# A change to a kernel

A Trainium2 kernel in raw Bass. Each change is traced through the code before it is run; then its result is given, and at the end why.

## The inputs

From the reference program:

~~~python
kernel_name = 'mk_flamingo_gated_d2_seqx_r8_6de8d7'
~~~

The reference program's inputs, by name, type and shape:

~~~text
x: float32 [16, 128, 256]
ctx_2048: float32 [16, 128, 256]
mask_Bx1x2048_fk1: float32 [16, 1, 256]
g_xattn: float32 [2]
g_ffn: float32 [2]
L0_xattn_time_decay: float32 [256]
L0_xattn_time_first: float32 [256]
L0_ffn_gate_w: float32 [704, 256]
L0_ffn_up_w: float32 [704, 256]
L0_ffn_down_w: float32 [256, 704]
L0_ffn_gate_s: float32 [704]
L0_ffn_up_s: float32 [704]
L0_ffn_down_s: float32 [256]
L1_xattn_Wq: float32 [128, 128]
L1_xattn_bq: float32 [128]
L1_xattn_Wk: float32 [128, 128]
L1_xattn_bk: float32 [128]
L1_xattn_Wv: float32 [128, 128]
L1_xattn_bv: float32 [128]
L1_ffn_Wg: float32 [256, 8]
L1_ffn_W1: float32 [8, 256, 352]
L1_ffn_W3: float32 [8, 256, 352]
L1_ffn_W2: float32 [8, 352, 256]
L1_ffn_sw1: float32 [256, 352]
L1_ffn_sw3: float32 [256, 352]
L1_ffn_sw2: float32 [352, 256]
~~~

## The kernel

This version passes the check below. Parts that the changes do not touch are left out, as marked.

~~~python
from contextlib import ExitStack
import concourse.bass as bass
from concourse import mybir
fp32 = mybir.dt.float32
bf16 = mybir.dt.bfloat16
u32 = mybir.dt.uint32
ALU = mybir.AluOpType
ACT = mybir.ActivationFunctionType
AX = mybir.AxisListType
P = 128
B, C = 16, 256
NG, GB = 4, 4
GT = GB * P
INTER = 704
NI = -(-INTER // P)
HEADS, HD = 16, 8
T = 256
NE, EH = 8, 352
# ... lines 19 to 24 stand in the diff
def width(i, n):
    return min(P, n - i * P)
class Chain:
    def __init__(self, eng, sem, start=0):
        self.eng, self.sem, self.start, self.n = eng, sem, start, 0
    def do(self, ins):
        ins.then_inc(self.sem, 1)
        self.n += 1
        return self.n
    def wait(self, n=None):
        self.eng.wait_ge(self.sem, self.start + (self.n if n is None else n))
def flamingo_kernel(nc, x, ctx, mask, g_xattn, g_ffn, time_decay, time_first, gate_wT, up_wT, down_wT,
# ... lines 37 to 44 stand in the diff
    with ExitStack() as keep:
        def sb(name, shape, dt=fp32, where=keep):
            return where.enter_context(nc.sbuf_tensor(name, shape, dt))
        def sem(name, where=keep):
            return where.enter_context(nc.semaphore(name))
        psum = keep.enter_context(nc.psum_tensor("psum", [P, 8 * 512], fp32))
        bank = [psum[:, i * 512:(i + 1) * 512] for i in range(8)]
        X = sb("X", [P, B, C])
        ident = sb("ident", [P, P])
        tg = sb("tg", [P, 4])
# ... lines 55 to 61 left out
        wsh2 = sb("wsh2", [P, NH, C])
# ... lines 63 to 68 left out
        maskT = sb("maskT", [P, 2, B])
        zeros = sb("zeros", [P, 2 * (C + 1)])
        space_w = sb("space_w", [P, 4 * INTER + NI * C])
        space_a = sb("space_a", [P, 4, 2 * GT])
# ... lines 73 to 79 stand in the diff
        stats4 = sb("stats4", [P, B, 6])
        mv4 = sb("mv4", [P, B, 2])
        veps4 = sb("veps4", [P, B])
        rstd4 = sb("rstd4", [P, B])
# ... lines 84 to 90 left out
        s_alone = {e: sem(f"s_alone_{e}") for e in ("sp", "dve", "pe", "pool")}
        def alone(eng):
            eng.sem_inc(s_alone[{nc.sync: "sp", nc.vector: "dve", nc.tensor: "pe", nc.gpsimd: "pool"}[eng]], 1)
        def layer_norm_stats(ch, src, n, stats=stats, mv=mv, veps=veps):
            for i in range(n):
                last = ch.do(ch.eng.bn_stats(stats[:, i, :], src(i)))
            ch.wait(last)
# ... lines 98 to 100 left out
            ch.wait()
            return ch.eng.tensor_scalar(veps[:, 0:n], mv[:, 0:n, 1], EPS, None, ALU.add)
        def layer_norm_steps(ch, src, dst, n, s_var, s_rstd, nth):
            layer_norm_stats(ch, src, n).then_inc(s_var, 1)
            ch.eng.wait_ge(s_rstd, nth)
            for i in range(n):
                last = ch.eng.tensor_scalar(dst(i), src(i), mv[:, i, 0:1], rstd[:, i:i + 1],
                                            ALU.subtract, ALU.mult)
# ... lines 109 to 112 left out
        def power_step(eng, n, s_var, s_rstd, nth):
            eng.wait_ge(s_var, nth)
            eng.tensor_tensor(rstd[:, 0:n], veps[:, 0:n], neghalf[:, 0:n], ALU.pow).then_inc(s_rstd, 1)
        def dve_statistics(ch, g):
            tiles = range(GB * g, GB * (g + 1))
            for t in tiles:
                ch.do(ch.eng.bn_stats(stats4[:, t, :], X[:, t, :]))
            ch.wait()
            for t in tiles:
                ch.do(ch.eng.bn_aggr(mv4[:, t, :], stats4[:, t, :]))
            ch.wait()
            ch.eng.tensor_scalar(veps4[:, GB * g:GB * (g + 1)], mv4[:, GB * g:GB * (g + 1), 1], EPS, None, ALU.add)\
                .then_inc(m_var, 1)
        def dve_normalise(dve, g):
            dve.wait_ge(m_rstd, g + 1)
            for t in range(GB * g, GB * (g + 1)):
                last = dve.tensor_scalar(Z4[:, t, 0:C], X[:, t, :], mv4[:, t, 0:1], rstd4[:, t:t + 1],
                                         ALU.subtract, ALU.mult)
# ... lines 131 to 135 left out
        def pe_turn4(pe, g, h, to):
# ... lines 137 to 139 left out
            for b in range(GB):
                last = pe.transpose(to[:, b * P:(b + 1) * P], Z4[:, GB * g + b, h * P:(h + 1) * P], ident[:])
            last.then_inc(m_z4T, 1)
        def dve_turn4(dve, g, h, to):
            dve.wait_ge(m_z4T, 2 * g + h + 1)
            dve.tensor_copy(ZT4[:, h, GT * g:GT * (g + 1)], to).then_inc(m_zt, 1)
        with ExitStack() as part:
            wkv = part.enter_context(ExitStack())
            def sbp(name, shape, dt=fp32):
                return sb(name, shape, dt, part)
            def sbw(name, shape, dt=fp32):
                return sb(name, shape, dt, wkv)
            def semp(name):
                return sem(name, part)
# ... lines 154 to 159 left out
            HP = sbp("HP", [P, 8, GT])
            CV = sbw("CV", [P, GB, C])
            dsb = sbw("dsb", [P, C])
# ... lines 163 to 172 left out
            DEC = sbw("DEC", [P, 2, GT])
# ... lines 174 to 177 left out
            Z1 = sbw("Z1", [P, GB, C])
# ... lines 179 to 188 left out
            SA = sbw("SA", [P, 2, GT])
            SB = sbw("SB", [P, 2, GT])
            NUM = sbw("NUM", [P, 2, GT])
            DEN = sbw("DEN", [P, 2, GT])
            Y = sbw("Y", [P, 2, GT])
# ... lines 194 to 198 left out
            s_id = semp("s_id")
            s_act0 = semp("s_act0")
            s_dv0 = semp("s_dv0")
            s_mT = semp("s_mT")
# ... lines 203 to 209 stand in the diff
            s_rstd1 = semp("s_rstd1")
            s_shift1 = semp("s_shift1")
            s_gate = semp("s_gate")
            s_xr = semp("s_xr")
# ... lines 214 to 235 left out
            WB = [bank[4], bank[5]]
            DB = [bank[6], bank[7]]
# ... lines 238 to 267 left out
            def dve_scans(dve, g, h):
                n = 2 * g + h
                flat = lambda t: t[:, h, :, :].rearrange("p b t -> p (b t)")
                dve.tensor_tensor_scan(out=SB[:, h, :], data0=DEC[:, h, :], data1=flat(EA), initial=0.0,
                                       op0=ALU.mult, op1=ALU.add).then_inc(s_scan, 1)
                dve.wait_ge(s_pab, 2 * n + 1)
                dve.tensor_tensor_scan(out=SA[:, h, :], data0=DEC[:, h, :], data1=flat(PA), initial=0.0,
                                       op0=ALU.mult, op1=ALU.add).then_inc(s_scan, 1)
            def pool_sums(pool, g, h):
                n = 2 * g + h
                flat = lambda t: t[:, h, :, :].rearrange("p b t -> p (b t)")
                pool.wait_ge(s_scan, 2 * n + 1)
                pool.tensor_tensor(DEN[:, h, :], SB[:, h, :], flat(EB), ALU.add).then_inc(s_den, 1)
                pool.wait_ge(s_scan, 2 * n + 2)
                pool.tensor_tensor(NUM[:, h, :], SA[:, h, :], flat(PB), ALU.add).then_inc(s_num, 1)
# ... lines 283 to 300 left out
            def dve_x1(dve, g):
                for k in range(2):
                    dve.wait_ge(s_yT, 2 * g + k + 1)
                    xs = X[:, bass.ds(GB * g + 2 * k, 2), :].rearrange("p b c -> p (b c)")
                    dve.scalar_tensor_tensor(out=xs, in0=WB[k][:, :], scalar=tg[:, 0:1], in1=xs,
                                             op0=ALU.mult, op1=ALU.add).then_inc(s_x1, 1)
# ... lines 307 to 329 left out
            def act_z1(act, g):
                act.wait_ge(s_shift1, g)
                act.wait_ge(s_kT, 2 * g)
                for i in range(GB):
                    last = act.activation(Z1[:, i, :], xt_tile(g)(i), ACT.Identity, bias=shift1[:, i:i + 1],
                                          scale=rstd1[:, i:i + 1])
# ... lines 336 to 342 left out
            def pe_z2T(pe, g):
                pe.wait_ge(s_z2, g + 1)
                pe.wait_ge(s_h, 1 + NI * g)
                for h in range(2):
                    for b in range(GB):
                        last = pe.transpose(bank[h][:, b * P:(b + 1) * P], Z2[:, b, h * P:(h + 1) * P], ident[:])
                    last.then_inc(s_z2T, 1)
            def act_zt(act, g):
                for h in range(2):
                    act.wait_ge(s_z2T, 2 * g + h + 1)
                    act.activation(ZT[:, h, :], bank[h][:, :], ACT.Copy).then_inc(s_zt, 1)
            HALF_I = INTER - (NI - 1) * P
            HALF_T = GT // 2
            def pe_gu(pe, g, i, sides=(0, 1)):
                for side in sides:
# ... lines 358 to 361 left out
                    to, w = bank[2 * (i % 2) + side], (gw, uw)[side]
# ... lines 363 to 370 left out
            def columns(i):
                return slice(0, HALF_T if i == NI - 1 else GT)
            def act_tanh(act, g, i):
                n = columns(i)
                act.wait_ge(s_gate, NI * g + i + 1)
                act.activation(TH[:, i % 2, n], bank[2 * (i % 2)][:, n], ACT.Tanh, scale=hgs[:, i:i + 1]).then_inc(s_th, 1)
            def dve_h1(dve, ch, g, i):
                n = columns(i)
                dve.wait_ge(s_th, NI * g + i + 1)
                ch.do(dve.scalar_tensor_tensor(out=H1[:, i % 2, n], in0=TH[:, i % 2, n], scalar=1.0,
                                               in1=bank[2 * (i % 2)][:, n], op0=ALU.add, op1=ALU.mult))
            def dve_h(dve, ch, g, i):
# ... lines 383 to 386 left out
                ch.wait()
                dve.scalar_tensor_tensor(out=HP[:, i, n], in0=H1[:, i % 2, n], scalar=hgu[:, i:i + 1],
                                         in1=bank[2 * (i % 2) + 1][:, n], op0=ALU.mult,
                                         op1=ALU.mult).then_inc(s_h, 1)
            def pe_down(pe, g, j, DB, between=None):
# ... lines 392 to 395 left out
                to = [DB[f][:, j * C:(j + 1) * C] for f in range(2)]
# ... lines 397 to 409 left out
            def dve_x2(dve, g, DB, ks=(0, 1)):
                for k in ks:
                    dve.wait_ge(s_dn, 1 + 2 * g + k + 1)
# ... lines 413 to 419 stand in the diff
                    for primed_sem in at_one:
                        sp.sem_inc(primed_sem, 1)
                    def load_x(g, landed=s_x):
                        sp.dma_start(X[:, bass.ds(GB * g, GB), :], xt[:, bass.ds(GB * g, GB), :]).then_inc(landed, 16)
                    def load_ctx(g):
                        sp.dma_start(CV[:, :, :], ct[:, bass.ds(GB * g, GB), :]).then_inc(s_c, 16)
# ... lines 426 to 433 left out
                    assert len(small) == N_SMALL
# ... lines 435 to 451 left out
                    for dst, src in ((wk[:], wkT), (wv[:], wvT),
                                     (wgt[:, :, 0:NE], Wg.rearrange("(h p) e -> p h e", p=P)),
# ... lines 454 to 458 left out
                    with sp.Fori(2, NG) as g:
# ... lines 460 to 464 left out
                    def same(row, n):
                        return row.unsqueeze(1).broadcast_to([B, n * HEADS, T])
                    def each(part, r):
                        return same(mparts[:, part, r, :], 1)
                    nil = zeros[0:B, 0:T // 2].bitcast(bf16)
# ... lines 470 to 473 left out
                            (mask_rows(1, 0, 1), each(2, 0)), (mask_rows(1, 1, 2), each(2, 1)), (mask_rows(1, 2, 3), each(2, 2)),
                            (mask_rows(1, 3, 4), each(2, 0)), (mask_rows(1, 4, 5), each(2, 1)),
                            (mask_rows(1, 5, 6), each(2, 0)), (mask_rows(1, 6, 12), same(onesb[:, :], 6))]
# ... lines 477 to 490 stand in the diff
                    act.activation(tg[:], gates[:], ACT.Tanh).then_inc(s_act0, 1)
                    act.activation(tdx[:], td[:], ACT.Exp).then_inc(s_act0, 1)
                    act.wait_ge(s_act0, 2)
                    act.activation(decay[:], tdx[:], ACT.Exp, scale=-1.0).then_inc(s_act0, 1)
# ... lines 495 to 512 left out
                    with act.Fori(0, NG - 2) as g:
# ... lines 514 to 517 left out
                def _(pool):
# ... lines 519 to 525 left out
                    pool.memset(zeros[:], 0.0).then_inc(s_pool0, 1)
# ... lines 527 to 529 left out
                    pool.affine_select(out=ident[:], in_=ident[:], compare_op=ALU.not_equal, fill=1.0, base=0,
                                       pattern=[[-1, P]], channel_multiplier=1).then_inc(s_id, 1)
# ... lines 532 to 550 left out
                    with pool.Fori(0, NG - 2) as g:
# ... lines 552 to 554 left out
                def _(pe):
                    pe.wait_ge(s_id, 1)
                    pe.wait_ge(s_mask, 16)
                    for h in range(2):
                        last = pe.transpose(bank[7][:, h * B:(h + 1) * B], mrow[:, h * P:(h + 1) * P], ident[0:B, 0:B])
# ... lines 560 to 584 left out
                def _(dve):
# ... lines 586 to 591 left out
                    def mask_part(r):
                        ch.wait()
# ... lines 594 to 598 left out
                        ch.wait()
                        ch.do(dve.tensor_tensor(mtmp[:, :, :], mtmp[:, :, :], mparts[:, :, r, :], ALU.subtract))
                    mask_part(0)
                    dve.wait_ge(s_ld, 16 * N_SMALL)
# ... lines 603 to 612 left out
                    ch.wait()
# ... lines 614 to 626 left out
                    dve.tensor_copy(maskT[:, :, :].rearrange("p h b -> p (h b)"), bank[7][:, 0:2 * B]).then_inc(s_mT2, 1)
# ... lines 628 to 632 left out
                    before = ch.n
# ... lines 634 to 660 left out
            with ExitStack() as att:
                def sbp(name, shape, dt=fp32):
                    return sb(name, shape, dt, att)
                def semp(name):
                    return sem(name, att)
# ... lines 666 to 816 left out
                def dve_stats(dve, ch, b, step):
                    if step == 0:
                        ch.do(dve.bn_stats(stats[:, 0, :], xb(b)))
                    elif step == 1:
                        ch.wait()
                        alone(dve)
                        ch.do(dve.bn_aggr(mv[:, 0, :], stats[:, 0, :]))
                    else:
                        ch.wait()
                        dve.tensor_scalar(veps[:, 0:1], mv[:, 0:1, 1], EPS, None, ALU.add).then_inc(a_var, 1)
                LN_COUNT = lambda b: 1 if isinstance(b, int) and b < GB else b - 2
                def dve_z3(dve, b):
# ... lines 829 to 832 left out
                    dve.tensor_scalar(Z3[:], xb(b), mv[:, n, 0:1], rstd[:, n:n + 1], ALU.subtract, ALU.mult).then_inc(a_z3, 1)
                def dve_vf(dve, b):
# ... lines 835 to 837 left out
                    dve.tensor_tensor(VF[:, :, :], MISC[:, 0:T].rearrange("p (s c) -> p s c", s=2),
                                      bvb[:, :].unsqueeze(1).broadcast_to([P, 2, P]), ALU.add).then_inc(a_vf, 1)
                def dve_reduce(dve, g, k, n, SBK=SBK):
# ... lines 841 to 844 left out
                    dve.tensor_reduce(MX[:, par, head_of(n), :], SBK[n % 2][:, :].rearrange("p (a s) -> p a s", a=2),
                                      axis=AX.X, op=ALU.max).then_inc(a_red, 1)
# ... lines 847 to 855 left out
                def dve_factors(dve, ch, b):
                    ch.wait()
                    rd = RD[:, :, :, :].rearrange("p t j i -> p t (j i)")
                    ch.do(dve.tensor_tensor(rd, rd, maskG[:, :, bass.ds(b, 1)].broadcast_to([P, 2, HEADS]), ALU.mult))
                def dve_y(dve, ch, b):
                    ch.wait()
# ... lines 862 to 871 left out
                def dve_x3(dve, b):
                    dve.wait_ge(a_yo, b + 1)
                    dve.tensor_tensor(xb(b), xb(b), MISC[:, 0:T], ALU.add).then_inc(a_x3, 1)
# ... lines 875 to 884 left out
                def act_part(act, b, r):
# ... lines 886 to 891 left out
                    act.activation(part_of(r), QK2, ACT.Copy).then_inc(a_part, 1)
                def act_nm(act, b):
# ... lines 894 to 896 left out
                    act.activation(NM[:], MISC[0:2 * HEADS, 0:P], ACT.Copy, scale=-1.0).then_inc(a_nm, 1)
# ... lines 898 to 904 left out
                def act_av(act, b):
                    act.wait_ge(a_pv, 8 * b + 8)
                    act.activation(AV[:, :, :].rearrange("p a t -> p (a t)"), PVB[:, :], ACT.Copy).then_inc(a_av, 1)
                def pool_masked(pool, g, k):
                    pool.wait_ge(a_qk, 2 * (GB * g + k) + 2)
                    pool.wait_ge(a_cx[k], 32 * (g + 1))
                    pool.tensor_tensor(QK2, QK2, MB[:, k, :].unsqueeze(1).broadcast_to([P, 2, T]), ALU.mult).then_inc(a_masked, 1)
                def pool_rest(pool, b, r):
                    pool.wait_ge(a_part, 2 * b + r + 1)
                    pool.tensor_tensor(QK2 if r == 0 else part_of(2), QK2, part_of(r), ALU.subtract).then_inc(a_rest, 1)
# ... lines 915 to 927 left out
                def pool_np(pool, pch, b):
# ... lines 929 to 932 left out
                    for r in range(2):
                        if r > 0:
                            pch.wait()
                        pch.do(pool.tensor_tensor(NP[:, r, :], NM[:], nil, ALU.add))
                        pch.wait()
# ... lines 938 to 943 left out
                def sp_ctx(sp, g, k):
                    sp.dma_start(CX[:, k, :], ctx[bass.ds(GB * g + k, 1), :, :].rearrange("b p c -> (b p) c")).then_inc(a_cx[k], 16)
                    sp.dma_start(MB[:, k, :], mask[bass.ds(GB * g + k, 1), :].broadcast_to([P, T])).then_inc(a_cx[k], 16)
# ... lines 947 to 984 left out
                def turns(eng, slot, ch, sem_, per_batch):
# ... lines 986 to 989 left out
                    group = lambda g: Chain(eng, sem_, after + per_batch * GB * (g - 1)) if ch else None
# ... lines 991 to 1005 left out
                with nc.Block() as block:
# ... lines 1007 to 1072 left out
                    def _(pool):
                        pch = Chain(pool, a_pool)
                        power_step(pool, GB, a_var, a_rstd, 1)
                        for b in range(AHEAD_V):
# ... lines 1077 to 1079 left out
                            if b == 0:
                                pch.do(pool.memset(VP[:, :, :, :, :], 0.0))
                                pch.wait()
# ... lines 1083 to 1086 left out
                                pch.wait()
# ... lines 1088 to 1193 left out
                    def _(dve):
# ... lines 1195 to 1199 left out
                        dve.tensor_scalar(maskG[:, :, :], maskT[:, :, :], tg[:, 1:2], None, ALU.mult).then_inc(a_mg, 1)
# ... lines 1201 to 1250 left out
        with ExitStack() as part:
            def sbp(name, shape, dt=fp32):
                return sb(name, shape, dt, part)
            def semp(name):
                return sem(name, part)
# ... lines 1256 to 1259 left out
            LT = sbp("LT", [P, GT])
            L = sbp("L", [P, B, NE])
            LX = sbp("LX", [P, B, NE])
            mxl = sbp("mxl", [P, B])
            sml = sbp("sml", [P, B])
            gate = sbp("gate", [P, B])
# ... lines 1266 to 1272 stand in the diff
            OHB = sbp("OHB", [P, NE, B], bf16)
            tri = sbp("tri", [P, P], bf16)
            ones = sbp("ones", [P, P], bf16)
            carry = sbp("carry", [P, NE, B])
            INC = sbp("INC", [P, NE, B])
            TOT = sbp("TOT", [P, NE, B])
            POS = sbp("POS", [P, NE, B])
            pos = sbp("pos", [P, B])
            keepm = sbp("keepm", [P, B])
            flat = sbp("flat", [P, B])
            flat_u = sbp("flat_u", [P, B], u32)
            TH = sbp("THs", [P, NH, GT])
            H1 = sbp("H1s", [P, NH, GT])
            HS = sbp("HS", [P, NH, GT])
# ... lines 1287 to 1298 stand in the diff
            m_lt = semp("m_lt")
            m_lb = semp("m_lb")
            m_lx = semp("m_lx")
# ... lines 1302 to 1307 stand in the diff
            m_th = semp("m_th")
            m_h = semp("m_h")
            m_dn = primed("m_dn")
            m_xs = primed("m_xs")
            e_w = [semp(f"e_w{s}") for s in range(2)]
            e_xd = [semp(f"e_xd{s}") for s in range(2)]
            e_xT = semp("e_xT")
            e_xt = semp("e_xt")
            e_gu = semp("e_gu")
            e_th = semp("e_th")
            e_h = semp("e_h")
# ... lines 1319 to 1328 stand in the diff
                @block.sync
                def _(sp):
                    for primed_sem in at_one:
                        sp.sem_inc(primed_sem, 1)
                    def load_w13(e, s):
                        for dst, src in ((WE1[:, s, :, :], W1), (WE3[:, s, :, :], W3)):
                            sp.dma_start(dst, src[bass.ds(e, 1), :, :].rearrange("e (h p) i -> p (e h) i", p=P))\
                              .then_inc(e_w[s], 16)
                    def load_w2(e, s):
                        sp.dma_start(WE2[:, s, 0:2, :], W2[bass.ds(e, 1), 0:2 * P, :]
                                     .rearrange("e (i p) c -> p (e i) c", p=P)).then_inc(e_w[s], 16)
                        sp.dma_start(WE2[0:EH - 2 * P, s, 2, :], W2[bass.ds(e, 1), 2 * P:EH, :]
                                     .rearrange("e p c -> (e p) c")).then_inc(e_w[s], 16)
                    def load_tokens(e, s):
                        sp.dma_start(XD[:, s, :, :], dispatched[bass.ds(CAP * e, CAP), :]
                                     .rearrange("(a p) c -> p a c", p=P)).then_inc(e_xd[s], 16)
                    for s in range(2):
                        load_w13(s, s)
                        load_w2(s, s)
# ... lines 1348 to 1406 stand in the diff
                        m = width(i, EH)
                        act.wait_ge(m_gu, NH * g + i + 1)
                        if not first:
                            act.wait_ge(m_h, NH * (g - 1) + i + 1)
                        act.activation(TH[0:m, i, :], bank[2 * i][0:m, :], ACT.Tanh, scale=0.5).then_inc(m_th, 1)
# ... lines 1412 to 1414 left out
                    act.activation(LT[:], bank[6], ACT.Copy).then_inc(m_lt, 1)
# ... lines 1416 to 1418 left out
                    with act.Fori(1, NG) as g:
                        for i in range(NH):
                            tanh_shared(g, i)
                    def turn_tokens(e, s):
                        act.wait_ge(e_xT, e + 1)
                        act.activation(XT[:, s, :, :].rearrange("p h t -> p (h t)"), bank[4], ACT.Copy).then_inc(e_xt, 1)
                    def tanh_expert(e, i, first=False):
                        m = width(i, EH)
                        act.wait_ge(e_gu, NH * e + i + 1)
# ... lines 1428 to 1456 stand in the diff
                        m = width(i, EH)
                        if not first and side == 0:
                            pe.wait_ge(m_h, NH * (g - 1) + i + 1)
                        for h in range(2):
                            last = pe.matmul(bank[2 * i + side][0:m, :], (wsh1, wsh3)[side][:, h, i * P:i * P + m],
                                             ZT4[:, h, bass.ds(GT * g, GT)], start=(h == 0), stop=(h == 1))
                        if side == 1:
                            last.then_inc(m_gu, 1)
                    def down_shared(g):
                        pe.wait_ge(m_xs, 1 + 2 * g)
                        for k in range(2):
                            for b in range(2):
                                t = 2 * k + b
                                for i in range(NH):
                                    if t == 0 and i in (0, NH - 1):
                                        pe.wait_ge(m_h, NH * g + (NH - 1 if i == 0 else NH))
                                    m = width(i, EH)
                                    last = pe.matmul(bank[6 + k][:, b * C:(b + 1) * C], HS[0:m, i, t * P:(t + 1) * P],
                                                     wsh2[0:m, i, :], start=(i == 0), stop=(i == NH - 1))
# ... lines 1476 to 1478 left out
                    for h in range(2):
                        pe_turn4(pe, NG - 1, h, bank[6 + h])
# ... lines 1481 to 1483 left out
                    for h in range(2):
                        for g in range(NG):
                            last = pe.matmul(bank[6][32 * g:32 * g + 32, :], wgt[:, h, :], ZT4[:, h, GT * g:GT * (g + 1)],
# ... lines 1487 to 1490 left out
                    for b in range(GB):
                        last = pe.transpose(bank[7][:, b * P:(b + 1) * P], LT[:, b * P:(b + 1) * P], ident[:])
# ... lines 1493 to 1495 left out
                    pe.wait_ge(m_pool, 9)
                    pe.matmul(bank[6][:, 0:NE * B], tri[:], flat2(OHB), start=True, stop=True)
                    pe.matmul(bank[6][:, NE * B:2 * NE * B], ones[:], flat2(OHB), start=True, stop=True).then_inc(m_cum, 1)
# ... lines 1499 to 1505 stand in the diff
                                gu_shared(g + 1, i, side)
                    down_shared(NG - 1)
                    def turn_tokens(e2, s):
                        e = 2 * e2 + s
                        pe.wait_ge(e_xd[s], 16 * (e2 + 1))
                        if not isinstance(e, int) or e > 0:
                            pe.wait_ge(e_xt, e)
                        for h in range(2):
                            for a in range(2):
                                last = pe.transpose(bank[4][:, h * CAP + a * P:h * CAP + (a + 1) * P],
                                                    XD[:, s, a, h * P:(h + 1) * P], ident[:])
                        last.then_inc(e_xT, 1)
                    def gu_expert(e2, s, i, first=False):
                        e = 2 * e2 + s
                        m = width(i, EH)
                        if i == 0:
                            pe.wait_ge(e_xt, e + 1)
                            pe.wait_ge(e_w[s], 64 * (e2 + 1))
                        if not first:
                            pe.wait_ge(e_h, NH * (e - 1) + i + 1)
                        for w, lo in ((WE1, 0), (WE3, CAP)):
                            for h in range(2):
                                last = pe.matmul(bank[i][0:m, lo:lo + CAP], w[:, s, h, i * P:i * P + m],
# ... lines 1529 to 1543 stand in the diff
                    turn_tokens(0, 1)
                    pe.wait_ge(m_xs, 1 + 2 * NG)
                    def step(e2, s, last=False):
                        e = 2 * e2 + s
                        ahead = (e2 + (s + 1) // 2, (s + 1) % 2)
                        gu_expert(*ahead, 0)
                        down_expert(e, s)
                        gu_expert(*ahead, 1)
                        if not last:
                            turn_tokens(e2 + 1, s)
                        gu_expert(*ahead, 2)
                    with pe.Fori(0, NE // 2 - 1) as e2:
                        for s in range(2):
                            step(e2, s)
                    step(NE // 2 - 1, 0, last=True)
                    down_expert(NE - 1, 1)
                @block.vector
                def _(dve):
                    ch = Chain(dve, m_dve)
                    def hidden_shared(ch, g, i):
                        m = width(i, EH)
                        dve.wait_ge(m_th, NH * g + i + 1)
                        ch.do(dve.scalar_tensor_tensor(out=H1[0:m, i, :], in0=TH[0:m, i, :], scalar=1.0,
                                                       in1=bank[2 * i][0:m, :], op0=ALU.add, op1=ALU.mult))
                        ch.wait()
                        dve.scalar_tensor_tensor(out=HS[0:m, i, :], in0=H1[0:m, i, :], scalar=0.5,
                                                 in1=bank[2 * i + 1][0:m, :], op0=ALU.mult, op1=ALU.mult).then_inc(m_h, 1)
                    dve_statistics(Chain(dve, m_ln, (NG - 1) * 2 * GB), NG - 1)
                    dve_normalise(dve, NG - 1)
                    hidden_shared(ch, 0, 0)
                    for h in range(2):
# ... lines 1575 to 1581 stand in the diff
                                          bank[7].rearrange("p (b g c) -> p b g c", b=GB, g=NG)[:, :, :, 0:NE]))
                    ch.wait()
                    ch.do(dve.tensor_reduce(mxl[:], L[:], axis=AX.X, op=ALU.max))
                    ch.wait()
                    dve.tensor_tensor(LX[:], L[:], over_e(mxl), ALU.subtract).then_inc(m_lx, 1)
                    ch.do(dve.tensor_tensor(key[:], L[:], over_e(mxl), ALU.is_equal))
                    ch.wait()
                    dve.wait_ge(m_pool, 9)
                    ch.do(dve.tensor_tensor(key[:], key[:], revf[:], ALU.mult))
                    ch.wait()
                    ch.do(dve.tensor_reduce(kmax[:], key[:], axis=AX.X, op=ALU.max))
                    ch.wait()
                    ch.do(dve.tensor_tensor(OH[:], key[:], over_e(kmax), ALU.is_equal))
                    ch.wait()
                    dve.tensor_copy(OHB[:].rearrange("p e b -> p b e"), OH[:]).then_inc(m_oh, 1)
                    dve.wait_ge(m_ex, 1)
                    ch.do(dve.tensor_reduce(sml[:], LX[:], axis=AX.X, op=ALU.add))
                    ch.wait()
                    ch.do(dve.reciprocal(gate[:], sml[:]))
                    dve.wait_ge(m_cum, 1)
                    ch.do(dve.tensor_copy(flat2(TOT), bank[6][:, NE * B:2 * NE * B]))
                    ch.wait()
                    ch.do(dve.tensor_tensor_scan(out=flat2(INC), data0=flat2(carry), data1=flat2(TOT), initial=0.0,
                                                 op0=ALU.mult, op1=ALU.add))
                    ch.wait()
                    ch.do(dve.tensor_tensor(flat2(POS), flat2(INC), flat2(TOT), ALU.subtract))
# ... lines 1608 to 1639 stand in the diff
                        add_shared(g)
                        for i in range(NH):
                            hidden_shared(ch, g + 1, i)
                    add_shared(NG - 1)
                    before += NH * (NG - 1)
                    def hidden_expert(ch, e, i):
                        m = width(i, EH)
                        dve.wait_ge(e_th, NH * e + i + 1)
# ... lines 1648 to 1671 stand in the diff
    from concourse import mybir as _mybir
    from concourse.bass_utils import run_bass_kernel_spmd as _run
    a = {k: _np.asarray(v) for k, v in inputs.items()}
# ... lines 1675 to 1690 left out
    for name, v in laid.items():
        arrays[f"in_{name}"] = _np.ascontiguousarray(v)
        args.append(nc.dram_tensor(f"in_{name}", v.shape, _mybir.dt.from_np(v.dtype), kind="ExternalInput").ap())
    args.append(nc.dram_tensor("out_x", (B, P, C), fp32, kind="ExternalOutput").ap())
# ... lines 1695 to 1697 left out
~~~

## The check

Each version is built for the chip and then run in the instruction-level simulator with its race detector on. The run must end, and the outputs must be finite and agree with the reference within bounds. A version can fail by a data race, a semaphore race, a deadlock, NaN or inf, wrong values, a read of memory that it has not written, or a refusal by the build. The simulator fills memory that was never written with NaN and refuses most reads of bytes that still belong to an earlier tile.

## Change 1, to the kernel above

~~~diff
--- before.py
+++ after.py
@@ -19,6 +19,7 @@
 NH = -(-EH // P)
 CAP = B * P // NE
 SLOTS = NE * CAP
+ROW = C + 2
 NEG = 1000000.0
 EPS = 1e-5
 STACK = 60
@@ -37,8 +38,8 @@
                     gate_s, up_s, down_s, wqT, bq, wkT, bk, wvT, bv, Wg, W1, W3, W2, sw1, sw3, sw2, out):
     stack_scr = nc.dram_tensor("stack_scr", [B, 2, STACK * HEADS, T], bf16).ap()
     max_scr = nc.dram_tensor("max_scr", [2, 3, 2 * HEADS, P], bf16).ap()
-    dispatched = nc.dram_tensor("dispatched", [SLOTS + B * P, C + 1], fp32).ap()
-    combined = nc.dram_tensor("combined", [1 + B * P, C], fp32).ap()
+    dispatched = nc.dram_tensor("dispatched", [SLOTS, ROW], fp32).ap()
+    out_rows = out.rearrange("b p c -> (b p) c")
     xt = x.rearrange("b p c -> p b c")
     ct = ctx.rearrange("b p c -> p b c")
     ot = out.rearrange("b p c -> p b c")
@@ -73,7 +74,7 @@
         gw = space_w[:, 0:2 * INTER].rearrange("p (h i) -> p h i", h=2)
         uw = space_w[:, 2 * INTER:4 * INTER].rearrange("p (h i) -> p h i", h=2)
         dw = space_w[:, 4 * INTER:].rearrange("p (i c) -> p i c", c=C)
-        Z4 = space_w[:, 0:B * (C + 1)].rearrange("p (b c) -> p b c", c=C + 1)
+        Z4 = space_w[:, 0:B * ROW].rearrange("p (b c) -> p b c", c=ROW)
         Z2 = space_a[:, 0, :].rearrange("p (b c) -> p b c", b=GB)
         ZT, TH, H1 = (space_a[:, i, :].rearrange("p (h t) -> p h t", h=2) for i in (1, 2, 3))
         ZT4 = space_a[:, :, :].rearrange("p a t -> p (a t)").rearrange("p (h t) -> p h t", h=2)
@@ -203,7 +204,6 @@
             s_mT2 = semp("s_mT2")
             s_mask = semp("s_mask")
             s_mp = semp("s_mp")
-            s_zero = semp("s_zero")
             s_mst = semp("s_mst")
             s_dvech = semp("s_dvech")
             s_var1 = semp("s_var1")
@@ -413,7 +413,7 @@
                     xs = X[:, bass.ds(GB * g + 2 * k, 2), :].rearrange("p b c -> p (b c)")
                     dve.scalar_tensor_tensor(out=xs, in0=DB[k][:, :], scalar=tg[:, 2:3], in1=xs,
                                              op0=ALU.mult, op1=ALU.add).then_inc(s_x2, 1)
-            N_SMALL, N_ROWS, N_ZERO = 15, 14, SLOTS // P // 2
+            N_SMALL, N_ROWS = 15, 14
             with nc.Block() as block:
                 @block.sync
                 def _(sp):
@@ -477,14 +477,7 @@
                     assert len(rows) == N_ROWS
                     for dst, src in rows:
                         sp.dma_start(dst, src).then_inc(s_mst, 16)
-                    dz = dispatched[0:SLOTS, :].rearrange("(p a b) c -> a p (b c)", p=P, b=2)
-                    for a in range(N_ZERO):
-                        sp.dma_start(dz[a], zeros[:, :]).then_inc(s_zero, 16)
-                    cz = combined[1:, :].rearrange("(p a b) c -> a p (b c)", p=P, b=2)
-                    for a in range(N_ZERO):
-                        sp.dma_start(cz[a], zeros[:, 0:2 * C]).then_inc(s_zero, 16)
                     sp.wait_ge(s_mst, 16 * N_ROWS)
-                    sp.wait_ge(s_zero, 2 * 16 * N_ZERO)
                 @block.scalar
                 def _(act):
                     act.wait_ge(s_ld, 16 * N_SMALL)
@@ -1266,7 +1259,12 @@
             rev = sbp("rev", [P, B, NE], mybir.dt.int32)
             revf = sbp("revf", [P, B, NE])
             tok = sbp("tok", [P, B], mybir.dt.int32)
-            tokf = sbp("tokf", [P, B])
+            cnt = sbp("cnt", [P, NE])
+            room = sbp("room", [P, NE])
+            upto = sbp("upto", [P, NE])
+            over = sbp("over", [P, NE, B])
+            nth = sbp("nth", [P, B])
+            spill = sbp("spill", [P, B])
             key = sbp("key", [P, B, NE])
             kmax = sbp("kmax", [P, B])
             OH = sbp("OH", [P, B, NE])
@@ -1287,12 +1285,12 @@
             WE1 = sbp("WE1", [P, 2, 2, EH])
             WE3 = sbp("WE3", [P, 2, 2, EH])
             WE2 = sbp("WE2", [P, 2, NH, C])
-            XD = sbp("XD", [P, 2, 2, C + 1])
-            to_u = sbp("to_u", [P, 2, 2], u32)
+            XD = sbp("XD", [P, 2, 2, ROW])
+            to_u = sbp("to_u", [P, NE, 2], u32)
+            to_g = sbp("to_g", [P, NE, 2])
             XT = sbp("XT", [P, 2, 2, CAP])
             HE = sbp("HE", [P, NH, CAP])
             OE = sbp("OE", [P, 2, 2, C])
-            GT_ = sbp("GT_", [P, B, C])
             m_pool = semp("m_pool")
             m_dve = semp("m_dve")
             m_lg = semp("m_lg")
@@ -1302,6 +1300,7 @@
             m_ex = semp("m_ex")
             m_oh = semp("m_oh")
             m_cum = semp("m_cum")
+            m_pos = semp("m_pos")
             m_flat = semp("m_flat")
             m_scat = semp("m_scat")
             m_gu = semp("m_gu")
@@ -1319,10 +1318,7 @@
             e_dn = primed("e_dn")
             e_oe = primed("e_oe")
             e_sc = [semp(f"e_sc{s}") for s in range(2)]
-            e_done = semp("e_done")
             m_id = semp("m_id")
-            m_gath = [semp(f"m_gath{g}") for g in range(NG)]
-            m_out = semp("m_out")
             m_stored = semp("m_stored")
             flat2 = lambda t: t[:, :, :].rearrange("p a b -> p (a b)")
             with nc.Block() as block:
@@ -1348,59 +1344,52 @@
                     sp.wait_ge(m_scat, 16 * B)
                     for s in range(2):
                         load_tokens(s, s)
+                    for g in range(NG):
+                        sp.wait_ge(m_xs, 1 + 2 * (g + 1))
+                        sp.dma_start(ot[:, GB * g:GB * (g + 1), :], X[:, GB * g:GB * (g + 1), :]).then_inc(m_stored, 16)
                     with sp.Fori(0, NE // 2 - 1) as e2:
                         for s in range(2):
                             e = 2 * e2 + s
                             sp.wait_ge(e_xT, e + 1)
                             alone(sp)
-                            sp.wait_ge(m_id, 1 + e + 1)
+                            sp.wait_ge(m_id, 2 * (e + 1))
                             alone(sp)
                             load_tokens(e + 2, s)
                             sp.wait_ge(e_gu, NH * e + NH)
                             alone(sp)
                             load_w13(e + 2, s)
-                            sp.wait_ge(e_dn, 1 + e + 1)
+                            sp.wait_ge(e_dn, 1 + 2 * (e + 1))
                             alone(sp)
                             load_w2(e + 2, s)
                     for s in range(2):
                         sp.wait_ge(e_sc[s], 2 * 16 * (NE // 2))
-                    for g in range(NG):
-                        sp.dma_start(GT_[:, GB * g:GB * (g + 1), :],
-                                     combined[1 + GT * g:1 + GT * (g + 1), :].rearrange("(b p) c -> p b c", p=P))\
-                          .then_inc(m_gath[g], 16)
-                    for g in range(NG):
-                        sp.wait_ge(m_out, GB * g + GB)
-                        sp.dma_start(ot[:, GB * g:GB * (g + 1), :], X[:, GB * g:GB * (g + 1), :]).then_inc(m_stored, 16)
                     sp.wait_ge(m_stored, 16 * NG)
                 @block.gpsimd
                 def _(pool):
-                    pool.sem_inc(e_done, 2)
                     pool.memset(ones[:], 1.0).then_inc(m_pool, 1)
                     pool.memset(tri[:], 1.0).then_inc(m_pool, 1)
                     pool.memset(carry[:, :, 0:1], 0.0).then_inc(m_pool, 1)
                     pool.memset(carry[:, :, 1:B], 1.0).then_inc(m_pool, 1)
                     pool.iota(rev[:], pattern=[[0, B], [-1, NE]], base=NE, channel_multiplier=0).then_inc(m_pool, 1)
-                    pool.iota(tok[:], pattern=[[P, B]], base=SLOTS, channel_multiplier=1).then_inc(m_pool, 1)
+                    pool.iota(tok[:], pattern=[[P, B]], base=0, channel_multiplier=1).then_inc(m_pool, 1)
                     pool.wait_ge(m_pool, 6)
                     pool.tensor_copy(revf[:], rev[:]).then_inc(m_pool, 1)
-                    pool.tensor_copy(tokf[:], tok[:]).then_inc(m_pool, 1)
+                    pool.tensor_copy(Z4[:, :, C], tok[:]).then_inc(m_pool, 1)
                     pool.affine_select(out=tri[:], in_=tri[:], compare_op=ALU.is_gt, fill=0.0, base=0,
                                        pattern=[[1, P]], channel_multiplier=-1).then_inc(m_pool, 1)
                     pool_power4(pool, NG - 1)
-                    pool.wait_ge(m_flat, 1)
-                    pool.wait_ge(m_id, 1)
+                    pool.wait_ge(m_flat, 2)
                     for t in range(B):
                         pool.indirect_dma_start(out=dispatched, out_offset=bass.IndirectOffsetOnAxis(ap=flat_u[:, t:t + 1], axis=0),
                                                 in_=Z4[:, t, :], in_offset=None).then_inc(m_scat, 16)
-                    with pool.Fori(0, NE // 2) as e2:
-                        for s in range(2):
-                            pool.wait_ge(e_oe, 1 + 2 * e2 + s + 1)
+                    pool.wait_ge(m_stored, 16 * NG)
+                    for e in range(NE):
+                        s = e % 2
+                        for a in range(2):
+                            pool.wait_ge(e_oe, 1 + 2 * e + a + 1)
                             alone(pool)
-                            for a in range(2):
-                                pool.indirect_dma_start(out=combined, out_offset=bass.IndirectOffsetOnAxis(ap=to_u[:, s, a:a + 1], axis=0),
-                                                        in_=OE[:, s, a, :], in_offset=None).then_inc(e_sc[s], 16)
-                            pool.wait_ge(e_sc[s], 2 * 16 * (e2 + 1))
-                            pool.sem_inc(e_done, 1)
+                            pool.indirect_dma_start(out=out_rows, out_offset=bass.IndirectOffsetOnAxis(ap=to_u[:, e, a:a + 1], axis=0),
+                                                    in_=OE[:, s, a, :], in_offset=None, compute_op=ALU.add).then_inc(e_sc[s], 16)
                 @block.scalar
                 def _(act):
                     def tanh_shared(g, i, first=False):
@@ -1428,29 +1417,28 @@
                         if not first:
                             act.wait_ge(e_h, NH * (e - 1) + i + 1)
                         act.activation(TH[0:m, i, 0:CAP], bank[i][0:m, 0:CAP], ACT.Tanh, scale=0.5).then_inc(e_th, 1)
-                    def result(e2, s):
-                        e = 2 * e2 + s
-                        act.wait_ge(e_dn, 1 + e + 1)
-                        act.wait_ge(e_done, e + 1)
-                        act.activation(OE[:, s, :, :].rearrange("p a c -> p (a c)"), bank[6], ACT.Copy).then_inc(e_oe, 1)
+                    def result(e):
+                        s = e % 2
+                        act.wait_ge(m_id, 2 * (e + 1))
+                        if e >= 2:
+                            act.wait_ge(e_sc[s], 2 * 16 * (e // 2))
+                        for a in range(2):
+                            act.wait_ge(e_dn, 1 + 2 * e + a + 1)
+                            act.activation(OE[:, s, a, :], bank[6 + a][:, 0:C], ACT.Copy,
+                                           scale=to_g[:, e, a:a + 1]).then_inc(e_oe, 1)
                     act.wait_ge(m_h, NH * NG)
                     turn_tokens(0, 0)
                     for i in range(NH):
                         tanh_expert(0, i, first=True)
                     turn_tokens(1, 1)
-                    def step(e2, s, last=False):
-                        e = 2 * e2 + s
+                    for e in range(NE - 1):
                         tanh_expert(e + 1, 0)
-                        result(e2, s)
+                        result(e)
                         tanh_expert(e + 1, 1)
-                        if not last:
-                            turn_tokens(e + 2, s)
+                        if e + 2 < NE:
+                            turn_tokens(e + 2, e % 2)
                         tanh_expert(e + 1, 2)
-                    with act.Fori(0, NE // 2 - 1) as e2:
-                        for s in range(2):
-                            step(e2, s)
-                    step(NE // 2 - 1, 0, last=True)
-                    result(NE // 2 - 1, 1)
+                    result(NE - 1)
                 @block.tensor
                 def _(pe):
                     def gu_shared(g, i, side, first=False):
@@ -1499,7 +1487,7 @@
                     with pe.Fori(0, NG - 1) as g:
                         for side in range(2):
                             gu_shared(g + 1, 0, side)
-                        pe.wait_ge(m_flat, 1)
+                        pe.wait_ge(m_pos, 1)
                         down_shared(g)
                         for i in range(1, NH):
                             for side in range(2):
@@ -1529,15 +1517,15 @@
                                                  XT[:, s, h, :], start=(h == 0), stop=(h == 1))
                         last.then_inc(e_gu, 1)
                     def down_expert(e, s):
-                        pe.wait_ge(e_oe, 1 + e)
+                        pe.wait_ge(e_oe, 1 + 2 * e)
                         for a in range(2):
                             for i in range(NH):
                                 if a == 0 and i in (0, NH - 1):
                                     pe.wait_ge(e_h, NH * e + (NH - 1 if i == 0 else NH))
                                 m = width(i, EH)
-                                last = pe.matmul(bank[6][:, a * C:(a + 1) * C], HE[0:m, i, a * P:(a + 1) * P],
+                                last = pe.matmul(bank[6 + a][:, 0:C], HE[0:m, i, a * P:(a + 1) * P],
                                                  WE2[0:m, s, i, :], start=(i == 0), stop=(i == NH - 1))
-                        last.then_inc(e_dn, 1)
+                            last.then_inc(e_dn, 1)
                     turn_tokens(0, 0)
                     for i in range(NH):
                         gu_expert(0, 0, i, first=True)
@@ -1575,7 +1563,6 @@
                         dve_turn4(dve, NG - 1, h, bank[6 + h])
                     hidden_shared(ch, 0, 1)
                     dve.wait_ge(m_pool, 9)
-                    dve.tensor_scalar(Z4[:, :, C], tokf[:], float(1 - SLOTS), None, ALU.add).then_inc(m_id, 1)
                     over_e = lambda v: v[:, :].unsqueeze(2).broadcast_to([P, B, NE])
                     dve.wait_ge(m_lb, 1)
                     ch.do(dve.tensor_copy(L[:, :, :].rearrange("p (g b) e -> p b g e", g=NG),
@@ -1608,32 +1595,52 @@
                     ch.wait()
                     ch.do(dve.tensor_tensor(flat2(POS), flat2(POS), bank[6][:, 0:NE * B], ALU.add))
                     ch.wait()
+                    dve.sem_inc(m_pos, 1)
+                    hidden_shared(ch, 0, 2)
                     ch.do(dve.tensor_tensor(key[:], OH[:], POS[:].rearrange("p e b -> p b e"), ALU.mult))
                     ch.wait()
                     ch.do(dve.tensor_reduce(pos[:], key[:], axis=AX.X, op=ALU.add))
                     ch.wait()
                     ch.do(dve.tensor_scalar(keepm[:], pos[:], float(CAP), None, ALU.is_lt))
+                    ch.do(dve.tensor_scalar(cnt[:], INC[:, :, B - 1], float(CAP), None, ALU.min))
+                    ch.do(dve.tensor_scalar(over[:, :, :], POS[:, :, :], float(CAP), 0.0, ALU.subtract, ALU.max))
+                    ch.wait()
+                    ch.do(dve.tensor_scalar(room[:], cnt[:], -1.0, float(CAP), ALU.mult, ALU.add))
+                    ch.do(dve.tensor_reduce(nth[:], over[:, :, :].rearrange("p e b -> p b e"), axis=AX.X, op=ALU.add))
+                    ch.wait()
+                    ch.do(dve.tensor_tensor_scan(out=upto[:], data0=carry[:, 0, 1:1 + NE], data1=room[:], initial=0.0,
+                                                 op0=ALU.mult, op1=ALU.add))
+                    ch.wait()
+                    ch.do(dve.tensor_tensor(upto[:], upto[:], room[:], ALU.subtract))
+                    ch.wait()
+                    by_e = lambda v: v[:, :].unsqueeze(1).broadcast_to([P, B, NE])
+                    ch.do(dve.tensor_tensor(key[:], by_e(upto), over_e(nth), ALU.is_le))
+                    ch.wait()
+                    ch.do(dve.tensor_tensor(key[:], key[:], by_e(cnt), ALU.mult))
+                    ch.wait()
+                    ch.do(dve.tensor_reduce(spill[:], key[:], axis=AX.X, op=ALU.add))
+                    ch.wait()
+                    ch.do(dve.tensor_tensor(spill[:], spill[:], nth[:], ALU.add))
                     ch.do(dve.tensor_scalar(flat[:], kmax[:], -float(CAP), float(SLOTS), ALU.mult, ALU.add))
                     ch.wait()
                     ch.do(dve.tensor_tensor(flat[:], flat[:], pos[:], ALU.add))
                     ch.wait()
-                    ch.do(dve.tensor_tensor(flat[:], flat[:], tokf[:], ALU.subtract))
+                    ch.do(dve.tensor_tensor(flat[:], flat[:], spill[:], ALU.subtract))
                     ch.wait()
                     ch.do(dve.tensor_tensor(flat[:], flat[:], keepm[:], ALU.mult))
                     ch.wait()
-                    ch.do(dve.tensor_tensor(flat[:], flat[:], tokf[:], ALU.add))
+                    ch.do(dve.tensor_tensor(flat[:], flat[:], spill[:], ALU.add))
                     ch.wait()
                     dve.tensor_copy(flat_u[:], flat[:]).then_inc(m_flat, 1)
                     ch.do(dve.tensor_tensor(gate[:], gate[:], keepm[:], ALU.mult))
                     ch.wait()
-                    dve.tensor_scalar(gate[:], gate[:], tg[:, 3:4], None, ALU.mult).then_inc(m_flat, 1)
+                    dve.tensor_scalar(Z4[:, :, C + 1], gate[:], tg[:, 3:4], None, ALU.mult).then_inc(m_flat, 1)
                     def add_shared(g):
                         for k in range(2):
                             dve.wait_ge(m_dn, 1 + 2 * g + k + 1)
                             xs = X[:, bass.ds(GB * g + 2 * k, 2), :].rearrange("p b c -> p (b c)")
                             dve.scalar_tensor_tensor(out=xs, in0=bank[6 + k], scalar=tg[:, 3:4], in1=xs,
                                                      op0=ALU.mult, op1=ALU.add).then_inc(m_xs, 1)
-                    hidden_shared(ch, 0, 2)
                     before = ch.n
                     with dve.Fori(0, NG - 1) as g:
                         ch = Chain(dve, m_dve, before + NH * g)
@@ -1648,24 +1655,18 @@
                         ch.do(dve.scalar_tensor_tensor(out=H1[0:m, i, 0:CAP], in0=TH[0:m, i, 0:CAP], scalar=1.0,
                                                        in1=bank[i][0:m, 0:CAP], op0=ALU.add, op1=ALU.mult))
                         if i == 0:
-                            dve.wait_ge(e_dn, 1 + e)
+                            dve.wait_ge(e_dn, 1 + 2 * e)
                         ch.wait()
                         dve.scalar_tensor_tensor(out=HE[0:m, i, :], in0=H1[0:m, i, 0:CAP], scalar=0.5,
                                                  in1=bank[i][0:m, CAP:2 * CAP], op0=ALU.mult, op1=ALU.mult).then_inc(e_h, 1)
-                    with dve.Fori(0, NE // 2) as e2:
-                        ch = Chain(dve, m_dve, before + 2 * NH * e2)
-                        for s in range(2):
-                            dve.wait_ge(e_xd[s], 16 * (e2 + 1))
-                            dve.wait_ge(e_done, 2 * e2 + s + 1)
-                            dve.tensor_copy(to_u[:, s, :], XD[:, s, :, C]).then_inc(m_id, 1)
-                            for i in range(NH):
-                                hidden_expert(ch, 2 * e2 + s, i)
-                    dve.wait_ge(m_xs, 1 + 2 * NG)
-                    dve.wait_ge(m_flat, 2)
-                    for t in range(B):
-                        dve.wait_ge(m_gath[t // GB], 16)
-                        dve.scalar_tensor_tensor(out=X[:, t, :], in0=GT_[:, t, :], scalar=gate[:, t:t + 1], in1=X[:, t, :],
-                                                 op0=ALU.mult, op1=ALU.add).then_inc(m_out, 1)
+                    ch = Chain(dve, m_dve, before)
+                    for e in range(NE):
+                        s = e % 2
+                        dve.wait_ge(e_xd[s], 16 * (e // 2 + 1))
+                        dve.tensor_copy(to_u[:, e, :], XD[:, s, :, C]).then_inc(m_id, 1)
+                        dve.tensor_copy(to_g[:, e, :], XD[:, s, :, C + 1]).then_inc(m_id, 1)
+                        for i in range(NH):
+                            hidden_expert(ch, e, i)
 def kernel(**inputs):
     import numpy as _np
     import concourse.bacc as _bacc
~~~

### Trace

1. The diff, in order.
   - `ROW = C + 2` = 258. `dispatched` becomes [2048, 258], `combined` goes, and `out_rows` views `out` as [2048, 256].
   - `Z4` gets stride 258.
   - `s_zero`, its zeroing DMAs and its wait go.
   - `tokf` and `GT_` go. `cnt`, `room`, `upto`, `over`, `nth`, `spill` and `to_g` arrive. `to_u` is indexed per expert.
   - `m_pos` arrives. `e_done`, `m_gath` and `m_out` go.
   - SP stores X to `out` before its expert loop.
   - Pool scatters with `compute_op=ALU.add`.
   - ACT unrolls and scales by `to_g`.
   - PE puts the two halves in banks 6 and 7 and counts `e_dn` twice per expert.
   - DVE moves `hidden_shared(ch, 0, 2)`, computes spill slots, writes the gate to column C+1 and unrolls its expert loop.

2. Space. `Z4` needs 16*258 = 4128 columns, and `space_w` has 4*704 + 6*256 = 4352. It fits. `GT_` frees 16 KiB per partition, far more than the new small tiles take. Any other view of columns 4112..4127 would be in lines left out.

3. Without zeroing, is every `dispatched` row written before `load_tokens`? A kept token goes to e*256 + pos. `over` = max(POS - 256, 0) counts the tokens of an expert already spilled before this token, so `nth` is this token's zero-based rank among spilled tokens. `cnt` = min(total, 256) and `room` = 256 - cnt. The scan uses `carry[:, 0, 1:9]`, eight ones since B = 16, and subtracting `room` makes `upto` exclusive.
   - Example: cnt = 256, 200, 256..., room = 0, 56, 0..., upto = 0, 0, 56.... For nth = 5, experts 0 and 1 satisfy `upto <= nth`; spill = 456 + 5 = 461 = 256 + 200 + 5, the sixth free slot of expert 1.
   - In general the sum of cnt[0..e] plus nth equals e*256 + cnt[e] + (nth - upto[e]).
   - There are 2048 tokens and 2048 slots, so the map is a permutation. `pool.wait_ge(m_flat, 2)` and `sp.wait_ge(m_scat, 16 * B)` order the writes before the reads.

4. Same-engine hazards in the new DVE chain. `cnt` and `over` are waited on before `room` and `nth`; `room` before the scan; `upto` before the subtract; both before `is_le`. `spill += nth` and the first `flat` share one wait. `key` is rewritten only after its reduce to `pos` was waited on. Each dependent pair has `ch.wait()` between it, which the Trainium skill's VectorE page demands even on one engine.

5. Does `m_pos` release bank 6 too early? `dve.sem_inc(m_pos, 1)` is a sequencer instruction and proves no completion by itself. The `ch.wait()` directly above it waits for the POS add, the last reader of bank 6; the TOT copy and the `L` copy of bank 7 were waited on earlier. PE may then overwrite banks 6 and 7.

6. Does the earlier `hidden_shared(ch, 0, 2)` block? It waits `m_th` >= 3, which needs gu_shared(0, 2). That call is in lines left out, but the PE loop starts at gu_shared(1, 0), so it precedes the loop. `down_shared(0)` waits `m_h` 2 then 3, both supplied without `m_flat`. `before = ch.n` is taken after the call, so the chain count holds.

7. Z4 side columns. Pool writes column C from `tok` after `m_pool` >= 6; increments total 4 + 2 + 2 + 1 = 9, and DVE waits 9. DVE normalises only 0:C, so the bytes are disjoint. The old `m_id` wait is replaced by `m_flat` 2, whose second increment is the column C+1 write itself; the pool copy reaches Pool through DVE's wait of 9. Index 0..2047 is exact in fp32. The gate is zero for a spilled token, so its row adds 0.

8. X store. SP waits `m_xs` >= 3, 5, 7, 9 for groups 0..3; `add_shared` adds two per group to the primed 1. No printed line writes X afterwards. These waits depend on no expert work, so stalling SP there closes no cycle. Pool waits `m_stored` 64, all four DMAs, before it accumulates. The DMA page warns that an accumulate loses writes landing between its read and write; the plain stores have landed by then.

9. Accumulates against each other. The 16 scatters are issued without waits between them, and queue order would not order completion. Do they share bytes? Each token occupies one slot, so indices are unique within and across DMAs; no row is touched twice. The old code already left the two `combined` scatters of one expert unordered. Whether the detector treats an accumulating scatter as touching all of `out` cannot be told here, and that remains a risk. Accumulation on the gpsimd queue is the form the DMA page permits.

10. Expert counters, PE and ACT.
    - e=0: `down_expert` waits `e_oe` 1; `e_dn` reaches 2 then 3; ACT waits 2 then 3 and raises `e_oe` to 2, 3.
    - e=3: PE waits 7, reached after results 0..2; ACT waits `e_dn` 8, 9.
    - e=7: PE waits 15; ACT waits 16, 17.
    - ACT reads bank 6 while PE fills bank 7, which are different banks. Bank 7's former reader is covered by `pe.wait_ge(m_xs, 1 + 2 * NG)`.
    - DVE waits `e_dn` 1+2e before rewriting HE, meaning both halves of e-1. SP's 1+2(e+1) frees WE2 likewise.

11. Buffers. OE slot s is rewritten at e >= 2 after `e_sc[s]` >= 32*(e//2): at e=2, 32; at e=7, 96. The DMAs of e cannot contribute early because they follow result(e). XD is reloaded after `e_xT` e+1 and `m_id` 2(e+1), covering the PE and both DVE copies. `to_u` and `to_g` have a slot per expert; ACT waits `m_id`, and Pool inherits that through `e_oe`. SP's last wait on `e_sc[s]` is 128 per slot = 4 experts * 2 * 16.

12. Deadlock by hand.
    - DVE e=2 needs `e_xd[0]` 32, from SP e=0 after `e_xT` 1 and `m_id` 2, both earlier.
    - ACT result(2) needs the scatter of e=0, which needs `m_stored` and `e_oe` 2, 3.
    - ACT turns tokens 2..7 at e=0..5, matching the PE loop; result(7) closes the tail after `down_expert(7)`.
    - DVE's last expert needs `e_dn` 15, from `down_expert(6)`.
    No cycle appears.

13. Operands. The per-partition `scale` on an ACTIVATE is legal by the ScalarE page; `Copy` with a pointer scale is not shown elsewhere in the code, so a small build risk stays. `compute_op` on the indirect DMA is also new.

14. Weighing up. No printed fault remains. The riskiest access is the accumulating scatter into `out`; `pool.wait_ge(m_stored, 16 * NG)` and the permutation of step 3 close it. The forecast is a pass, with residual risk in the detector's view of the scatters and in builder rules.

Verdict before the run: it passes the check (chance of passing: 80 in 100).

### Result

The version passed the check. It also gave the right result on a Trainium2 chip.

## Why change 1 passed

A near version failed with a data race:

~~~text
PsumBankConflict: PSUM bank conflict (core 0): Activation READ(psum) and the earlier PE WRITE(psum) both use PSUM bank 6, partitions 0-31, and nothing orders them: the earlier instruction is PE instruction #2222 and engine Activation is only synchronized with PE instructions through #2219.
Prior Instruction I-6665 :  PE Matmult out=[dt.float32@psum_set+3328:[[4096, 128], [1, 256]]] in=[dt.float32@WE2_set+512:[[1536, 96], [1, 256]], dt.float32@HE_set+640:[[768, 96], [1, 128]]] start_tensor_calc=False stop_tensor_calc=True tile_size=(128, 128) tile_position=(0, 0)  update:S[e_dn]++1
[cut]
~~~

From that version to this one:

~~~diff
--- before.py
+++ after.py
@@ -1425,5 +1425,5 @@
                         for a in range(2):
                             act.wait_ge(e_dn, 1 + 2 * e + a + 1)
-                            act.activation(OE[:, s, a, :], bank[6][:, a * C:(a + 1) * C], ACT.Copy,
+                            act.activation(OE[:, s, a, :], bank[6 + a][:, 0:C], ACT.Copy,
                                            scale=to_g[:, e, a:a + 1]).then_inc(e_oe, 1)
                     act.wait_ge(m_h, NH * NG)
@@ -1524,5 +1524,5 @@
                                     pe.wait_ge(e_h, NH * e + (NH - 1 if i == 0 else NH))
                                 m = width(i, EH)
-                                last = pe.matmul(bank[6][:, a * C:(a + 1) * C], HE[0:m, i, a * P:(a + 1) * P],
+                                last = pe.matmul(bank[6 + a][:, 0:C], HE[0:m, i, a * P:(a + 1) * P],
                                                  WE2[0:m, s, i, :], start=(i == 0), stop=(i == NH - 1))
                             last.then_inc(e_dn, 1)
~~~

The easiest place to break is the new overlap in the expert tail. `result` now starts on half a=0 as soon as `act.wait_ge(e_dn, 1 + 2 * e + a + 1)` is met, while PE is still multiplying half a=1. `bank[6 + a][:, 0:C]`, written the same way in the matmul and in the activation, puts the halves in banks 6 and 7, so ACT reads one bank while PE writes the other.

The near version kept both halves in bank 6. Its message shows the pair: an Activation read of bank 6 against a PE write at `psum_set+3328`. As 3328 = 6*512 + 256, that write is half a=1 of bank 6. It is #2222, with `stop_tensor_calc=True`, while ACT is synchronized only through #2219. Instructions #2220 to #2222 are three, which fits NH = 3 matmuls of half a=1, so #2219 is likely the last one of half a=0. Disjoint columns do not help: the Trainium skill's PSUM page sets the conflict by bank and quadrant, and the message agrees.

The kernel before the change also kept both halves in bank 6, but there `last.then_inc(e_dn, 1)` came once, after all six matmuls, and `result` waited for it.

Reuse across experts is held by `pe.wait_ge(e_oe, 1 + 2 * e)`: both reads of expert e-1 precede the next writes.

The trace in hindsight. The forecast was right. Step 10 decided it: it runs the doubled `e_dn` and `e_oe` counts and closes the overlap with the separate banks. Recounted, e=3 gives a PE wait of 7 and ACT waits of 8 and 9; e=7 gives 15, then 16 and 17. Two sentences of the trace are false. Step 2 says that any other view of columns 4112..4127 would be in left-out lines, but the printed `dw = space_w[:, 4 * INTER:]` covers columns 2816..4351; the old `Z4`, which ended at column 4111, already overlapped the same last block of `dw`. Step 9 says that the 16 scatters have no waits between them, but Pool waits on `e_oe` before each one, and from e=2 on ACT's wait on `e_sc[s]` orders the scatters of expert e after those of e-2; only those of one expert and of neighbouring experts are unordered. Step 14 ranked the accumulating scatter as riskiest, whereas the near run broke at the bank. The result settles the open doubts of steps 9 and 13: the detector accepts the unordered scatters to distinct rows, and the build takes `Copy` with a per-partition scale and the accumulating indirect DMA. Step 6 rests partly on left-out lines: the place of `gu_shared(0, 2)`.

To carry over. When one completion signal is split so that a reader starts on the first half of a PSUM result while TensorE still writes the second, check that the halves lie in different banks; disjoint columns of one bank still conflict.
